# A change to a kernel

A Trainium2 kernel in raw Bass. Each change is traced through the code before it is run; then its result is given, and at the end why.

## The inputs

The reference program's inputs, by name, type and shape:

~~~text
L0_attn_x: float32 [8, 512, 128]
L0_attn_w_qkv: float32 [384, 128]
L0_attn_w_out: float32 [128, 128]
L0_attn_b_out: float32 [128]
L0_ffn_gate_w: float32 [8, 128]
L0_ffn_w1: float32 [8, 128, 352]
L0_ffn_w2: float32 [8, 352, 128]
L0_ffn_w3: float32 [8, 128, 352]
L0_ffn_sw1: float32 [128, 192]
L0_ffn_sw2: float32 [192, 128]
L0_ffn_sw3: float32 [128, 192]
L0_c: float32 [8, 128]
L0_wmod: float32 [128, 768]
L1_attn_wq_lat: float32 [128, 32]
L1_attn_wk_lat: float32 [128, 32]
L1_attn_wv_lat: float32 [128, 32]
L1_attn_wq_heads: float32 [32, 128]
L1_attn_wk_heads: float32 [32, 128]
L1_attn_wv_heads: float32 [32, 128]
L1_attn_w_proj: float32 [128, 128]
L1_attn_b_proj: float32 [128]
L1_ffn_Wr: float32 [128, 8]
L1_ffn_W1: float32 [8, 128, 128]
L1_ffn_W2: float32 [8, 128, 128]
L1_c: float32 [8, 128]
L1_wmod: float32 [128, 768]
~~~

## The kernel

This version passes the check below. Parts that the changes do not touch are left out, as marked.

~~~python
from contextlib import ExitStack
import numpy as np
import concourse.bass as bass
from concourse import mybir
F32 = mybir.dt.float32
BF16 = mybir.dt.bfloat16
U32 = mybir.dt.uint32
ALU = mybir.AluOpType
ACT = mybir.ActivationFunctionType
AX = mybir.AxisListType
NB, S, D = 8, 512, 128
NT = S // 128
N = 2 * NB
H, DH = 16, 8
E = 8
NG = H // 4
NSTK = 4
NES = 4
NMT = 2 * (2 * S) // 128 + E - 1
NXL = (NMT + 3) // 4
KA, KB = 6 * DH, 6 * DH + 3
MC, ML, MH = float(2.0 ** 43), -float(2.0 ** -3), -float(2.0 ** 83)
SC0 = float(128 ** (-0.5))
SC1 = float(1.0 / np.sqrt(8).astype(np.float32))
EPS = 1e-5
ONES = float(np.array([0x3F803F80], np.uint32).view(np.float32)[0])
# ... lines 27 to 31 left out
    def __init__(self, eng):
        self.eng, self.seen = eng, {}
    def wait_ge(self, sem, value):
        if self.seen.get(sem.name, 0) < value:
            self.eng.wait_ge(sem, value)
            self.seen[sem.name] = value
class Plan:
    LAG = {"PE": 0.33, "DVE": 0.16, "ACT": 0.18, "POOL": 0.1, "SP": 1.8}
    def __init__(self):
        self.work = {}
    def add(self, engine, key, weight, urgency, after=(), lag=None, mode="full", opens=0, closes=()):
        lag = self.LAG[engine] if lag is None else lag
        self.work[key] = (engine, weight, urgency, [a for a in after if a in self.work], lag, mode, opens, closes)
    @staticmethod
    def choose(banks, n, t):
        if n == 1:
            sets = [(b,) for b in banks]
        else:
            sets = [(b, b + 1) for b in banks if b + 1 in banks]
        return min(sets, key=lambda g: (max([t] + [banks[b] for b in g]), -g[0] if n == 1 else g[0]), default=None)
    def settle(self):
        nxt = {k: [] for k in self.work}
# ... lines 54 to 64 left out
        held, mode = {}, None
# ... lines 66 to 112 left out
SLACK, SWITCH = 0.05, 0.5
T_ON_DVE = [i >= N - 2 for i in range(N)]
def after_t(i):
    return ("t_rv" if T_ON_DVE[i] else "t_res", i)
def d_on_dve(i, e):
    return i == N - 1 and e % 2 == 1
def weighed(i, e):
    return ("d_wv" if d_on_dve(i, e) else "d_wt", i, e)
def plan():
    p = Plan()
    add = p.add
    def load(name, urgency, lag, cost=0.6):
        add("SP", ("ld", name), cost, urgency, lag=lag)
# ... lines 126 to 155 left out
    for i in range(N):
# ... lines 157 to 176 left out
        add("PE", ("p_v", i), 0.95, i + 0.15, [x, ("ld", f"w{l}"), ("pv", i - 2, NG - 1, NT - 1)], opens=1)
        add("ACT", ("p_vs", i), 0.49, i + 0.15, [("p_v", i), ("c_pool",), ("pv", i - 2, NG - 1, NT - 1)], closes=[("p_v", i)])
# ... lines 179 to 240 left out
        if big:
# ... lines 242 to 244 left out
            add("POOL", ("r_hx", i), 2.6, u, [("f_norm", i), ("t_gt", i), ("m_st", 0)] + [("r_sc", q - 1, t) for t in range(8)])
# ... lines 246 to 255 left out
        if big and i % 2:
# ... lines 257 to 261 left out
            add("DVE", ("rr_pos", q), 2.15, u, [("rr_a", q), ("g_ga", 2 * q - 3, NT - 1)])
            add("DVE", ("rr_tex", q), 0.95, u, [("rr_pos", q), ("x_reg", q - 2, 1)])
            for t in range(8):
                add("POOL", ("r_sc", q, t), 1.6, u, [("rr_pos", q), ("r_hx", i - (t < NT)), ("c_h",), ("x_ld", q - 2, NXL - 1)], lag=2.5)
            u = i + 2.6
            for h in range(2):
                for j in range(12 * h, 12 if h == 0 else NMT):
                    if j % 12 == 0:
                        add("PE", ("x_reg", q, h), 0.8, u, [("rr_tex", q), ("x_dn", q - (h == 0), NMT - 1 if h == 0 else 11)])
                    L = j // 4
                    u = i + 2.6 + 2.0 * j / NMT
                    if j % 4 == 0:
                        n = min(4, NMT - j)
                        add("SP", ("x_ld", q, L), 0.45, u - 0.2, [("r_sc", q, t) for t in range(8)]
# ... lines 276 to 282 left out
                    for c in range(2):
                        add("PE", ("x_up", q, j, c), 0.59, u, [("x_hst", q, L), ("x_reg", q, h), ("ld", f"f{2 * c + 1}"), ("x_gate",) + j2, ("x_ht",) + j2], opens=1)
# ... lines 285 to 294 left out
            for c in range(2):
# ... lines 296 to 298 left out
                for t in range(NT):
                    n2 = (i0, t - 2) if t > 1 else (i0 - 1, t + 2)
                    add("POOL", ("g_ga", i0, t), 2.2, u, [("x_st", q, L) for L in range(NXL)] + [("g_w",) + n2], lag=2.5)
                    add("DVE", ("g_w", i0, t), 0.58, u, [("g_ga", i0, t), ("g_x", i0 - 1), ("m_st", 1)])
                add("POOL", ("g_x", i0), 2.6, u, [("g_w", i0, NT - 1), ("g_gc", i0), ("s_x", i0)])
        if not big:
            u = i + 2.35
            add("DVE", ("d_comb", i), 0.43, u, [("f_idx", i)])
            add("PE", ("d_turn", i), 0.2, u, [("d_comb", i)], opens=1)
            add("ACT", ("d_cc", i), 0.16, u, [("d_turn", i), ("d_cst", i - 1)], closes=[("d_turn", i)])
            add("SP", ("d_cst", i), 0.4, u, [("d_cc", i)], lag=1.2)
            for e in range(E):
                u = i + 2.35 + 0.11 * e
                e2 = (i, e - 2) if e > 1 else (i - 1, E - 2 + e)
                e3 = (i, e - 3) if e > 2 else (i - 1, E - 3 + e)
                old = [("s_dn", NB - 1), ("s_gate", NB - 1, 0), ("s_gate", NB - 1, 1)] + [("r_sc", NB // 2 - 1, t) for t in range(8)]
                add("SP", ("d_cb", i, e), 0.5, u - 0.1, [("d_cst", i), weighed(*e3)] + old, lag=3.0)
# ... lines 316 to 318 left out
                if d_on_dve(i, e):
                    add("DVE", ("d_wv", i, e), 0.6, u, [("d_sq", i, e), ("d_cb", i, e)])
                else:
                    add("POOL", ("d_wt", i, e), 1.3, u, [("d_sq", i, e), ("d_cb", i, e)])
                add("PE", ("d_dn", i, e), 0.92, u, [weighed(i, e), ("ld", "r2")] + ([("d_dn", i, e - 1)] if e else [("s_x", NB - 1), ("d_x", i - 1)]),
                    opens=int(e == 0))
            add("DVE", ("d_y", i), 0.61, u, [("d_dn", i, E - 1), ("t_gt", i), ("d_x", i - 1)], closes=[("d_dn", i, 0)])
            if i == N - 1:
                add("DVE", ("d_xv", i), 0.6, u, [("d_y", i), after_t(i)])
                add("POOL", ("d_out", i), 0.9, u, [("d_xv", i)])
            else:
                add("POOL", ("d_x", i), 1.3, u, [("d_y", i), after_t(i)])
                add("POOL", ("d_out", i), 0.9, u, [("d_x", i)])
    return p.settle()
def program(nc, xin, cT, wm, w0, wf1, wf3, wf2, w1, wr1, wr2, bo, out):
    ctx = ExitStack()
    with ctx:
        def sb(name, shape, dt=F32):
            return ctx.enter_context(nc.sbuf_tensor(name, shape, dt))
        def dram(name, shape, dt=F32):
            return nc.dram_tensor(name, shape, dt, kind="Internal").ap()
        X = sb("X", [128, NB * NT, D])
# ... lines 341 to 346 left out
        r2 = sb("r2", [128, E, 128])
# ... lines 348 to 350 left out
        ident = sb("ident", [128, 128])
# ... lines 352 to 355 left out
        QS = [sb(f"QS{i}", [128, 4, S], BF16) for i in range(NSTK)]
        KS = [sb(f"KS{i}", [128, 4, S], BF16) for i in range(NSTK)]
        VS = [sb(f"VS{i}", [128, NT, H, 16]) for i in range(2)]
        ES = [sb(f"ES{i}", [128, 2, S]) for i in range(NES)]
        US = [sb(f"US{i}", [128, S]) for i in range(2)]
        OT = sb("OT", [128, S])
        DR = sb("DR", [128, S])
        DC = sb("DC", [128, 2, 64])
# ... lines 364 to 375 left out
        GT = [sb(f"GT{i}", [128, 4, 128]) for i in range(2)]
        GC = sb("GC", [128, 128])
        hx = [sb(f"hx{i}", [128, NT, D]) for i in range(2)]
# ... lines 379 to 382 left out
        gr = [sb(f"gr{i}", [128, D]) for i in range(4)]
# ... lines 384 to 386 left out
        pos = [sb(f"pos{i}", [128, 2, 8], U32) for i in range(2)]
# ... lines 388 to 396 left out
        before = sb("before", [128, 128], BF16)
        onesb = sb("onesb", [128, 128], BF16)
        lg = sb("lg", [128, 6, NT, E])
        comb = sb("comb", [128, E, NT])
# ... lines 401 to 405 left out
        hd = [sb(f"hd{i}", [128, S]) for i in range(2)]
# ... lines 407 to 410 left out
        yS = sb("yS", [128, NT, 128])
        cb = [sb("cb", [128, S])[:, :]] + [x[:, :, :].rearrange("p t f -> p (t f)") for x in hx]
        cbt = sb("cbt", [32, 128])
        psum = ctx.enter_context(nc.psum_tensor("ps", [128, 8, 512], F32))
# ... lines 415 to 418 left out
        d_c = [dram(f"d_c{i}", [E, S]) for i in range(NB)]
        d_r = [dram(f"d_r{i}", [H, S]) for i in range(N)]
        d_g = dram("d_g", [2, NB, 4, 128])
        d_h = [dram(f"d_h{i}", [NMT * 128, D]) for i in range(2)]
        d_y = [dram(f"d_y{i}", [NMT * 128, D]) for i in range(NB // 2)]
# ... lines 424 to 428 left out
        todo, bank, emptied, _ = plan()
        DMAS = {"stack": (4, 12), "max_st": (2, 1), "max_ld": (4, 2), "u_st": (2, 1), "u_ld": (1, 2), "t_st": (1, 1),
                "t_ld": (1, 1), "t_gt": (2, 1), "x_ld": (1, 1), "x_st": (2, 1), "g_gc": (1, 1), "m_st": (2, 1), "d_cst": (1, 1), "d_cb": (3, 1), "m_ld": (2, 2)}
# ... lines 432 to 436 left out
        for k in total:
            if k not in DMAS and k not in ("ld", "p_store", "r_sc", "g_ga", "d_out", "c_h", "c_code"):
                s[k] = ctx.enter_context(nc.semaphore(k))
        for k, (slots, _) in DMAS.items():
            for m in range(slots):
                s[k, m] = ctx.enter_context(nc.semaphore(f"{k}{m}"))
        for name in [k[1] for k in todo["SP"] if k[0] == "ld"] + ["c_h", "c_code", "out"]:
            s["ld", name] = ctx.enter_context(nc.semaphore(f"ld_{name}"))
        for n in range(2):
            s["p_store", n] = ctx.enter_context(nc.semaphore(f"p_store{n}"))
            s["r_sc", n] = ctx.enter_context(nc.semaphore(f"r_sc{n}"))
        for name in ("t_mul", "r_hm", "rstd_a"):
            s[name] = ctx.enter_context(nc.semaphore(name))
        rstd_a = {u: n + 1 for n, u in enumerate(u for u in todo["POOL"] if u[0] in ("p_rstd", "f_rstd"))}
        for n in range(4):
            s["g_ga", n] = ctx.enter_context(nc.semaphore(f"g_ga{n}"))
        def on(*k):
            if k[0] == "ld":
                return s[k], 16
            if k[0] == "p_store":
                return s["p_store", k[2]], 48 * (k[1] + 1)
            if k[0] in DMAS:
                slots, n = DMAS[k[0]]
                return s[k[0], (nth[k] - 1) % slots], 16 * n * ((nth[k] - 1) // slots + 1)
            return s[k[0]], nth[k]
        def slot(*k):
            return s[k[0], (nth[k] - 1) % DMAS[k[0]][0]]
        def ps(*k):
            return psum[:, bank[k][0], :]
        def ps2(*k):
            b0, b1 = bank[k]
            return psum[:, b0:b1 + 1:b1 - b0, :]
        def tile_before(p, j, n):
            m = NMT * p + j - n
            return m // NMT, m % NMT
        block = ctx.enter_context(nc.Block())
        @block.tensor
        def _(eng):
# ... lines 475 to 477 left out
            def open_banks(u):
                q.wait_ge(*on("c_ps"))
                for k in emptied[u]:
                    q.wait_ge(*on(*k))
            for u in todo["PE"]:
# ... lines 483 to 563 left out
                elif k == "pv":
# ... lines 565 to 570 left out
                    for a in range(4):
                        ex = ("expo", i, g // 2, g % 2, j, a // 2)
                        q.wait_ge(*on(*ex))
                        mm = eng.matmul(psum[32 * a:32 * a + 16, b, q0:S], VS[i % 2][:, j, 4 * g + a, :],
# ... lines 575 to 661 left out
                elif k == "d_up":
# ... lines 663 to 665 left out
                    open_banks(u)
                    eng.matmul(ps(*u), r1[:, e, :], hF[i % 2][:, :], start=True, stop=True).then_inc(s["d_up"], 1)
                elif k == "d_turn":
                    i = u[1]
                    q.wait_ge(*on("d_comb", i))
                    open_banks(u)
                    eng.transpose(ps(*u)[0:32, 0:128], comb[:, :, :].rearrange("p e t -> p (e t)"), ident[:, :]).then_inc(s[k], 1)
                elif k == "d_dn":
                    i, e = u[1:]
                    q.wait_ge(*on(*weighed(i, e)))
                    q.wait_ge(*on("ld", "r2"))
                    if e == 0:
                        open_banks(u)
                    for t in range(NT):
                        mm = eng.matmul(ps("d_dn", i, 0)[:, 128 * t:128 * t + 128], hd[e % 2][:, 128 * t:128 * t + 128], r2[:, e, :],
                                        start=(e == 0 and t == 0), stop=(e == E - 1), skip_group_check=True)
                    mm.then_inc(s["d_dn"], 1)
        @block.vector
        def _(eng):
            q = Queue(eng)
            own = ctx.enter_context(nc.semaphore("own"))
            n_own = 0
            for u in todo["DVE"]:
# ... lines 689 to 735 left out
                elif k in ("p_stats", "f_stats"):
# ... lines 737 to 742 left out
                    else:
                        q.wait_ge(*on("g_x", i - NB))
# ... lines 745 to 895 left out
                    eng.tensor_scalar(yS[:, :, :], ps("s_dn", i).rearrange("p (t f) -> p t f", t=NT), 0.5, None,
                                      ALU.mult).then_inc(s[k], 1)
# ... lines 898 to 971 left out
                        q.wait_ge(*on("x_ht", *tile_before(p, j, 2)))
                    eng.scalar_tensor_tensor(out=hdx[m][:, :], in0=tx[m][:, :], scalar=1.0, in1=ps("x_up", p, j, 0)[:, 0:352],
                                             op0=ALU.add, op1=ALU.mult).then_inc(s[k], 1)
# ... lines 975 to 979 left out
                    eng.tensor_tensor(hdx[m][:, :], ps("x_up", p, j, 1)[:, 0:352], hdx[m][:, :], ALU.mult).then_inc(s[k], 1)
                elif k == "x_y":
                    p, j = u[1:]
                    L = NXL * p + j // 4
# ... lines 984 to 988 left out
                    eng.tensor_copy(ys[L % 2][:, j % 4, :], ps("x_dn", p, j)[:, 0:128]).then_inc(s[k], 1)
# ... lines 990 to 1004 left out
                elif k == "d_comb":
# ... lines 1006 to 1013 left out
                    if i > NB:
                        q.wait_ge(*on("d_turn", i - 1))
                    eng.tensor_tensor(comb[:, :, :].rearrange("p e t -> p t e"), lg[:, 4, :, :], lg[:, 5, :, :], ALU.add).then_inc(s[k], 1)
# ... lines 1017 to 1024 left out
                elif k == "d_wv":
                    i, e = u[1:]
                    q.wait_ge(*on("d_sq", i, e))
                    q.wait_ge(*on("d_cb", i, e))
                    eng.tensor_tensor(hd[e % 2][:, :], hd[e % 2][:, :], cb[(E * i + e) % 3], ALU.mult).then_inc(s[k], 1)
                elif k == "d_y":
                    i = u[1]
                    q.wait_ge(*on("d_dn", i, E - 1))
                    q.wait_ge(*on("t_gt", i))
                    if i > NB:
                        q.wait_ge(*on("d_x", i - 1))
                    else:
                        q.wait_ge(s["s_x"], 2 * NB)
                    eng.tensor_tensor(yS[:, :, :], ps("d_dn", i, 0).rearrange("p (t f) -> p t f", t=NT),
                                      GT[i % 2][:, 3:4, :].broadcast_to([128, NT, 128]), ALU.mult).then_inc(s[k], 1)
                elif k == "d_xv":
                    i, b = u[1], u[1] % NB
                    xs = X[:, NT * b:NT * b + NT, :]
                    q.wait_ge(*on("d_y", i))
                    eng.tensor_tensor(xs, xs, yS[:, :, :], ALU.add).then_inc(s[k], 1)
        @block.scalar
        def _(eng):
            q = Queue(eng)
            for u in todo["ACT"]:
# ... lines 1049 to 1094 left out
                elif k == "p_vs":
                    i = u[1]
                    q.wait_ge(s["c_pool"], 18)
                    if i >= 2:
                        q.wait_ge(*on("pv", i - 2, NG - 1, NT - 1))
                    q.wait_ge(*on("p_v", i))
                    eng.activation(VS[i % 2][:, :, :, 0:8], ps("p_v", i).rearrange("p (t h d) -> p t h d", t=NT, h=H),
# ... lines 1102 to 1123 left out
                    eng.activation(US[g % 2][:, :], ps("pv", i, g, 0), ACT.Copy).then_inc(s[k], 1)
# ... lines 1125 to 1149 left out
                        q.wait_ge(*on("x_gate", *tile_before(p, j, 2)))
                    q.wait_ge(*on("x_up", p, j, 0))
                    eng.activation(tx[(NMT * p + j) % 2][:, :], ps("x_up", p, j, 0)[:, 0:352], ACT.Tanh, scale=0.5).then_inc(s[k], 1)
# ... lines 1153 to 1155 left out
                        q.wait_ge(*on("x_dn", *tile_before(p, j, 2)))
                    q.wait_ge(*on("x_ht", p, j))
                    eng.activation(hxT[(NMT * p + j) % 2][:, :], ps("x_ht", p, j)[:, 0:384], ACT.Copy).then_inc(s[k], 1)
# ... lines 1159 to 1166 left out
                elif k == "d_cc":
                    i = u[1]
                    if i > NB:
                        q.wait_ge(*on("d_cst", i - 1))
                    q.wait_ge(*on("d_turn", i))
                    eng.activation(cbt[:, :], ps("d_turn", i)[0:32, 0:128], ACT.Copy).then_inc(s[k], 1)
        @block.gpsimd
        def _(eng):
            q = Queue(eng)
            c_pool = s["c_pool"]
            for u in todo["POOL"]:
# ... lines 1178 to 1251 left out
                elif k == "r_sc":
                    p, t8 = u[1:]
# ... lines 1254 to 1258 left out
                    for c in range(2):
                        eng.indirect_dma_start(
                            out=d_h[p % 2][:, :], out_offset=bass.IndirectOffsetOnAxis(ap=pos[p % 2][:, c, t8:t8 + 1], axis=0),
                            in_=hx[t8 // NT][:, t8 % NT, :], in_offset=None,
                            bounds_check=NMT * 128 - 1).then_inc(s["r_sc", p % 2], 16)
# ... lines 1264 to 1272 left out
                elif k == "g_ga":
                    i, t = u[1:]
                    n, p, t8 = NT * i + t, i // 2, NT * (i % 2) + t
                    for L in range(NXL - 2, NXL):
# ... lines 1277 to 1279 left out
                    for c in range(2):
                        m = 2 * (n % 2) + c
                        eng.indirect_dma_start(
                            out=gr[m][:, :], out_offset=None, in_=d_y[p][:, :],
                            in_offset=bass.IndirectOffsetOnAxis(ap=pos[p % 2][:, c, t8:t8 + 1], axis=0),
                            bounds_check=NMT * 128 - 1).then_inc(s["g_ga", m], 16)
# ... lines 1286 to 1295 left out
                elif k == "d_wt":
                    i, e = u[1:]
                    q.wait_ge(*on("d_sq", i, e))
                    q.wait_ge(*on("d_cb", i, e))
                    eng.tensor_tensor(hd[e % 2][:, :], hd[e % 2][:, :], cb[(E * i + e) % 3], ALU.mult).then_inc(s[k], 1)
                elif k == "d_x":
                    i, b = u[1], u[1] % NB
                    xs = X[:, NT * b:NT * b + NT, :]
                    q.wait_ge(*on("d_y", i))
                    q.wait_ge(*on(*after_t(i)))
                    eng.tensor_tensor(xs, xs, yS[:, :, :], ALU.add).then_inc(s[k], 1)
                elif k == "d_out":
                    i, b = u[1], u[1] % NB
                    if i < N - 1:
                        q.wait_ge(*on("d_x", i))
# ... lines 1311 to 1314 left out
        def _(eng):
# ... lines 1316 to 1321 left out
            for u in todo["SP"]:
# ... lines 1323 to 1326 left out
                elif k == "c_code":
                    q.wait_ge(s["c_pool"], 22)
# ... lines 1329 to 1393 left out
                elif k == "t_gt":
# ... lines 1395 to 1397 left out
                    if i >= 2:
# ... lines 1399 to 1401 left out
                        else:
                            q.wait_ge(*on("d_y", i - 2))
# ... lines 1404 to 1431 left out
                elif k == "d_cst":
                    i = u[1]
                    q.wait_ge(*on("d_cc", i))
                    eng.dma_start(d_c[i - NB].rearrange("e (t c) -> (e t) c", t=NT), cbt[:, :]).then_inc(slot(*u), 16)
                elif k == "d_cb":
                    i, e = u[1:]
                    n = E * (i - NB) + e
                    q.wait_ge(*on("d_cst", i))
                    if n >= 3:
                        q.wait_ge(*on(*weighed((n - 3) // E + NB, (n - 3) % E)))
                    else:
                        q.wait_ge(s["r_sc", 1], 512)
                    eng.dma_start(cb[(E * i + e) % 3], d_c[i - NB][e].partition_broadcast(128)).then_inc(slot(*u), 16)
# ... lines 1445 to 1451 left out
def kernel(**inputs):
# ... lines 1453 to 1458 left out
    def cols(w, n):
        out = _np.zeros((128, n), w.dtype)
        out[:w.shape[0], :w.shape[1]] = w
        return out
# ... lines 1463 to 1473 left out
    def up(w, s):
        return _np.concatenate([w.transpose(1, 0, 2).reshape(128, 8 * 352), s], 1)
    def down(w, s):
        out = _np.zeros((26, 128, 128), w.dtype)
        a = _np.zeros((8, 384, 128), w.dtype)
        a[:, :352] = w
        out[:24] = a.reshape(24, 128, 128)
        b = _np.zeros((256, 128), w.dtype)
        b[:192] = s
        out[24:] = b.reshape(2, 128, 128)
        return out.transpose(1, 0, 2)
# ... lines 1485 to 1499 left out
    for name, a in args.items():
        a = _np.ascontiguousarray(a)
        arrays[name] = a
        aps.append(nc.dram_tensor(name, a.shape, _mybir.dt.from_np(a.dtype), kind="ExternalInput").ap())
    o = nc.dram_tensor("y", (8, 512, 128), _mybir.dt.float32, kind="ExternalOutput").ap()
# ... lines 1505 to 1508 left out
~~~

## The check

Each version is built for the chip and then run in the instruction-level simulator with its race detector on. The run must end, and the outputs must be finite and agree with the reference within bounds. A version can fail by a data race, a semaphore race, a deadlock, NaN or inf, wrong values, a read of memory that it has not written, or a refusal by the build. The simulator fills memory that was never written with NaN and refuses most reads of bytes that still belong to an earlier tile. The race detector takes semaphore waits and drains, with what follows from them, as order. Queue order serves between TensorE's matmuls and transposes, except in the row-tile case below; on another engine it does not order a compute instruction's write after an earlier compute instruction's read, whatever the distance. It also counts as data races, when nothing orders them, two engines on one PSUM bank and 32-partition quadrant, reads included; two matmuls from different row tiles of one tiling mode into one bank and quadrant; and two Pool instructions in which different Q7 cores both read or both write the same 16 partitions, the cores being counted from each operand's start partition. A wait on an engine's compute instruction covers its earlier compute instructions. Most reads of SBUF or PSUM bytes last written under another tensor's name are refused, padding included.

## Change 1, to the kernel above

~~~diff
--- before.py
+++ after.py
@@ -35,13 +35,15 @@
         if self.seen.get(sem.name, 0) < value:
             self.eng.wait_ge(sem, value)
             self.seen[sem.name] = value
+SHIFT = {"t": -0.22, "s": 0.97, "p": -0.17, "stack": -0.17, "pv": 0.11, "f": 0.54, "d": 0.83, "x": 1.14, "max": -0.29, "r": 0.15, "rr": 0.15, "u": -0.06}
 class Plan:
-    LAG = {"PE": 0.33, "DVE": 0.16, "ACT": 0.18, "POOL": 0.1, "SP": 1.8}
+    LAG = {"PE": 0.43, "DVE": 0.26, "ACT": 0.28, "POOL": 0.2, "SP": 1.8}
     def __init__(self):
         self.work = {}
     def add(self, engine, key, weight, urgency, after=(), lag=None, mode="full", opens=0, closes=()):
         lag = self.LAG[engine] if lag is None else lag
-        self.work[key] = (engine, weight, urgency, [a for a in after if a in self.work], lag, mode, opens, closes)
+        urgency += SHIFT.get(key[0].split("_")[0], 0.0)
+        self.work[key] = (engine, weight, urgency, after, lag, mode, opens, closes)
     @staticmethod
     def choose(banks, n, t):
         if n == 1:
@@ -50,6 +52,7 @@
             sets = [(b, b + 1) for b in banks if b + 1 in banks]
         return min(sets, key=lambda g: (max([t] + [banks[b] for b in g]), -g[0] if n == 1 else g[0]), default=None)
     def settle(self):
+        self.work = {k: (*v[:3], [a for a in v[3] if a in self.work], *v[4:]) for k, v in self.work.items()}
         nxt = {k: [] for k in self.work}
         left, ready = {}, {}
         cands = {e: [] for e in self.LAG}
@@ -110,14 +113,11 @@
                     cands[self.work[n][0]].append(n)
         assert sum(map(len, todo.values())) == len(self.work)
         return todo, bank, emptied, max(free.values())
-SLACK, SWITCH = 0.05, 0.5
+SLACK, SWITCH = 0.05, 0.1
+SPREAD = 2.3, 2.2
 T_ON_DVE = [i >= N - 2 for i in range(N)]
 def after_t(i):
     return ("t_rv" if T_ON_DVE[i] else "t_res", i)
-def d_on_dve(i, e):
-    return i == N - 1 and e % 2 == 1
-def weighed(i, e):
-    return ("d_wv" if d_on_dve(i, e) else "d_wt", i, e)
 def plan():
     p = Plan()
     add = p.add
@@ -174,8 +174,8 @@
             add("ACT", ("p_mid", i, n), 0.52, u, [("p_sub", i, n)])
             add("POOL", ("p_lo", i, n), 1.16, u, [("p_mid", i, n)])
             add("SP", ("p_store", i, n), 1.9, u, [("p_lo", i, n)])
-        add("PE", ("p_v", i), 0.95, i + 0.15, [x, ("ld", f"w{l}"), ("pv", i - 2, NG - 1, NT - 1)], opens=1)
-        add("ACT", ("p_vs", i), 0.49, i + 0.15, [("p_v", i), ("c_pool",), ("pv", i - 2, NG - 1, NT - 1)], closes=[("p_v", i)])
+        add("PE", ("p_v", i), 0.95, i + 0.15, [x, ("ld", f"w{l}"), ("pv", i - 3, NG - 1, NT - 1)], opens=1)
+        add("ACT", ("p_vs", i), 0.49, i + 0.15, [("p_v", i), ("c_pool",), ("pv", i - 3, NG - 1, NT - 1)], closes=[("p_v", i)])
         for f in range(2):
             add("SP", ("stack", i, f), 6.3, i + 0.2 + 0.1 * f,
                 [("p_store", i, 0), ("p_store", i, 1), ("c_ks",), ("bscore", i - 2, f, 1, NT - 1, 1)], lag=4.9)
@@ -242,7 +242,7 @@
             q = i // 2
             u = i + 2.4
             add("DVE", ("r_keep", i), 0.25, u, [("f_idx", i), ("rr_pos", (i - 1) // 2 if i % 2 == 0 else -1), ("g_w", 2 * q - 3, NT - 1)])
-            add("POOL", ("r_hx", i), 2.6, u, [("f_norm", i), ("t_gt", i), ("m_st", 0)] + [("r_sc", q - 1, t) for t in range(8)])
+            add("POOL", ("r_hx", i), 2.6, u, [("f_norm", i), ("t_gt", i), ("m_st", 0)] + [("r_sc", q - 1, 7, 1)])
             for n in range(2):
                 u = i + 2.4 + 0.15 * n
                 add("PE", ("s_up", i, n, 0), 0.9, u, [("f_ht", i), ("ld", "f1"), ("s_dn", i - 1), ("s_gate", i - 1, n)], opens=1)
@@ -259,20 +259,23 @@
             add("DVE", ("rr_oh", q), 0.14, u, [("r_keep", i - 1), ("r_keep", i)])
             add("PE", ("rr_mm", q), 0.3, u, [("rr_oh", q)], opens=1)
             add("DVE", ("rr_a", q), 0.91, u, [("rr_mm", q)], closes=[("rr_mm", q)])
-            add("DVE", ("rr_pos", q), 2.15, u, [("rr_a", q), ("g_ga", 2 * q - 3, NT - 1)])
+            add("DVE", ("rr_pos", q), 2.15, u, [("rr_a", q), ("g_ga", 2 * q - 3, NT - 1, 1)])
             add("DVE", ("rr_tex", q), 0.95, u, [("rr_pos", q), ("x_reg", q - 2, 1)])
+            last = ("rr_pos", q)
             for t in range(8):
-                add("POOL", ("r_sc", q, t), 1.6, u, [("rr_pos", q), ("r_hx", i - (t < NT)), ("c_h",), ("x_ld", q - 2, NXL - 1)], lag=2.5)
+                for c in range(2):
+                    add("POOL", ("r_sc", q, t, c), 1.28, u, [last, ("rr_pos", q), ("r_hx", i - (t < NT)), ("c_h",), ("x_ld", q - 2, NXL - 1)], lag=2.1)
+                    last = ("r_sc", q, t, c)
             u = i + 2.6
             for h in range(2):
                 for j in range(12 * h, 12 if h == 0 else NMT):
                     if j % 12 == 0:
-                        add("PE", ("x_reg", q, h), 0.8, u, [("rr_tex", q), ("x_dn", q - (h == 0), NMT - 1 if h == 0 else 11)])
+                        add("PE", ("x_reg", q, h), 2.0, u, [("rr_tex", q), ("x_dn", q - (h == 0), NMT - 1 if h == 0 else 11)])
                     L = j // 4
                     u = i + 2.6 + 2.0 * j / NMT
                     if j % 4 == 0:
                         n = min(4, NMT - j)
-                        add("SP", ("x_ld", q, L), 0.45, u - 0.2, [("r_sc", q, t) for t in range(8)]
+                        add("SP", ("x_ld", q, L), 0.45, u - 0.2, [last]
                             + [("x_turn", q, L - 1) if L else ("x_turn", q - 1, NXL - 1)], lag=3.1)
                         add("PE", ("x_turn", q, L), 0.11 * n, u - 0.15, [("x_ld", q, L), ("x_up", q, j - 5, 1) if L > 1 else ("x_up", q - 1, NMT - 4 if L == 0 else NMT - 1, 1)], opens=1)
                         add("ACT", ("x_hst", q, L), 0.06 + 0.11 * n, u - 0.15,
@@ -280,8 +283,11 @@
                              ("m_st", 1)], closes=[("x_turn", q, L)])
                     j1 = (q, j - 1) if j else (q - 1, NMT - 1)
                     j2 = (q, j - 2) if j > 1 else (q - 1, NMT - 2 + j)
+                    beside = i + SPREAD[0] + SPREAD[1] * j / NMT
+                    k = int(32 * (beside % 1))
                     for c in range(2):
-                        add("PE", ("x_up", q, j, c), 0.59, u, [("x_hst", q, L), ("x_reg", q, h), ("ld", f"f{2 * c + 1}"), ("x_gate",) + j2, ("x_ht",) + j2], opens=1)
+                        add("PE", ("x_up", q, j, c), 0.59, u, [("x_hst", q, L), ("x_reg", q, h), ("ld", f"f{2 * c + 1}"), ("x_gate",) + j2, ("x_ht",) + j2]
+                            + [("score", int(beside), k // 16, k // 4 % 4, k % 4)], opens=1)
                     add("ACT", ("x_th", q, j), 0.36, u, [("x_up", q, j, 0), ("x_gate",) + j2])
                     add("DVE", ("x_gate", q, j), 0.42, u, [("x_th", q, j), ("x_ht",) + j2], closes=[("x_up", q, j, 0)])
                     add("DVE", ("x_mul", q, j), 0.42, u, [("x_gate", q, j), ("x_up", q, j, 1)], closes=[("x_up", q, j, 1)])
@@ -298,36 +304,38 @@
                 add("SP", ("g_gc", i0), 0.6, u - 0.3, [("m_st", 0), ("g_x", i0 - 1)], lag=5.0)
                 for t in range(NT):
                     n2 = (i0, t - 2) if t > 1 else (i0 - 1, t + 2)
-                    add("POOL", ("g_ga", i0, t), 2.2, u, [("x_st", q, L) for L in range(NXL)] + [("g_w",) + n2], lag=2.5)
-                    add("DVE", ("g_w", i0, t), 0.58, u, [("g_ga", i0, t), ("g_x", i0 - 1), ("m_st", 1)])
+                    n1 = (i0, t - 1) if t else (i0 - 1, NT - 1)
+                    for k in range(2):
+                        add("POOL", ("g_ga", i0, t, k), 1.28, u, [("x_st", q, L) for L in range(NXL)] + [last, ("g_ga",) + n1 + (1,), ("g_w",) + n2], lag=2.1)
+                        last = ("g_ga", i0, t, k)
+                    add("DVE", ("g_w", i0, t), 0.58, u, [last, ("g_x", i0 - 1), ("m_st", 1)])
                 add("POOL", ("g_x", i0), 2.6, u, [("g_w", i0, NT - 1), ("g_gc", i0), ("s_x", i0)])
         if not big:
             u = i + 2.35
-            add("DVE", ("d_comb", i), 0.43, u, [("f_idx", i)])
-            add("PE", ("d_turn", i), 0.2, u, [("d_comb", i)], opens=1)
-            add("ACT", ("d_cc", i), 0.16, u, [("d_turn", i), ("d_cst", i - 1)], closes=[("d_turn", i)])
-            add("SP", ("d_cst", i), 0.4, u, [("d_cc", i)], lag=1.2)
+            add("DVE", ("d_comb", i), 0.43, u, [("f_idx", i), ("d_y", i - 2, E - 1)])
             for e in range(E):
                 u = i + 2.35 + 0.11 * e
                 e2 = (i, e - 2) if e > 1 else (i - 1, E - 2 + e)
-                e3 = (i, e - 3) if e > 2 else (i - 1, E - 3 + e)
-                old = [("s_dn", NB - 1), ("s_gate", NB - 1, 0), ("s_gate", NB - 1, 1)] + [("r_sc", NB // 2 - 1, t) for t in range(8)]
-                add("SP", ("d_cb", i, e), 0.5, u - 0.1, [("d_cst", i), weighed(*e3)] + old, lag=3.0)
+                e1 = (i, e - 1) if e else (i - 1, E - 1)
+                old = [("s_dn", NB - 1), ("s_gate", NB - 1, 0), ("s_gate", NB - 1, 1)]
                 add("PE", ("d_up", i, e), 0.88, u, [("f_ht", i), ("ld", "r1"), ("d_sq",) + e2, ("d_dn",) + e2] + old, opens=1)
                 add("ACT", ("d_relu", i, e), 0.49, u, [("d_up", i, e), ("d_sq",) + e2] + old, closes=[("d_up", i, e)])
                 add("DVE", ("d_sq", i, e), 0.6, u, [("d_relu", i, e), ("d_dn",) + e2] + old)
-                if d_on_dve(i, e):
-                    add("DVE", ("d_wv", i, e), 0.6, u, [("d_sq", i, e), ("d_cb", i, e)])
+                add("PE", ("d_dn", i, e), 0.92, u, [("d_sq", i, e), ("ld", "r2"), ("d_comb", i), ("d_add", i, e - 2), ("d_x", i - 1)], opens=1)
+                if e == 0:
+                    add("DVE", ("d_y", i, e), 0.61, u, [("d_dn", i, e), ("d_comb", i), ("d_x", i - 1)], closes=[("d_dn", i, e)])
                 else:
-                    add("POOL", ("d_wt", i, e), 1.3, u, [("d_sq", i, e), ("d_cb", i, e)])
-                add("PE", ("d_dn", i, e), 0.92, u, [weighed(i, e), ("ld", "r2")] + ([("d_dn", i, e - 1)] if e else [("s_x", NB - 1), ("d_x", i - 1)]),
-                    opens=int(e == 0))
-            add("DVE", ("d_y", i), 0.61, u, [("d_dn", i, E - 1), ("t_gt", i), ("d_x", i - 1)], closes=[("d_dn", i, 0)])
+                    add("DVE", ("d_y", i, e), 0.61, u, [("d_dn", i, e), ("d_add", i, e - 1), ("d_add",) + (i - 1, E - 1)],
+                        closes=[("d_dn", i, e)])
+                    if (i, e) == (N - 1, E - 1):
+                        add("DVE", ("d_av", i), 0.6, u, [("d_y", i, e), ("d_add", i, e - 1)])
+                    else:
+                        add("POOL", ("d_add", i, e), 1.3, u, [("d_y", i, e), ("d_y", i, 0)])
             if i == N - 1:
-                add("DVE", ("d_xv", i), 0.6, u, [("d_y", i), after_t(i)])
+                add("DVE", ("d_xv", i), 1.2, u, [("d_av", i), ("t_gt", i), after_t(i)])
                 add("POOL", ("d_out", i), 0.9, u, [("d_xv", i)])
             else:
-                add("POOL", ("d_x", i), 1.3, u, [("d_y", i), after_t(i)])
+                add("POOL", ("d_x", i), 2.6, u, [("d_add", i, E - 1), ("t_gt", i), after_t(i)])
                 add("POOL", ("d_out", i), 0.9, u, [("d_x", i)])
     return p.settle()
 def program(nc, xin, cT, wm, w0, wf1, wf3, wf2, w1, wr1, wr2, bo, out):
@@ -355,7 +363,7 @@
         half = sb("half", [128, NT])
         QS = [sb(f"QS{i}", [128, 4, S], BF16) for i in range(NSTK)]
         KS = [sb(f"KS{i}", [128, 4, S], BF16) for i in range(NSTK)]
-        VS = [sb(f"VS{i}", [128, NT, H, 16]) for i in range(2)]
+        VS = [sb(f"VS{i}", [128, NT, H, 16]) for i in range(3)]
         ES = [sb(f"ES{i}", [128, 2, S]) for i in range(NES)]
         US = [sb(f"US{i}", [128, S]) for i in range(2)]
         OT = sb("OT", [128, S])
@@ -397,7 +405,7 @@
         before = sb("before", [128, 128], BF16)
         onesb = sb("onesb", [128, 128], BF16)
         lg = sb("lg", [128, 6, NT, E])
-        comb = sb("comb", [128, E, NT])
+        comb = [sb(f"comb{i}", [128, NT, E]) for i in range(2)]
         m8 = sb("m8", [128, NT, 8])
         i8 = sb("i8", [128, NT, 8], U32)
         if8 = sb("if8", [128, NT, 8])
@@ -409,14 +417,12 @@
         hxT = [sb(f"hxT{i}", [128, 384]) for i in range(2)]
         yT = sb("yT", [128, NT, 128])
         yS = sb("yS", [128, NT, 128])
-        cb = [sb("cb", [128, S])[:, :]] + [x[:, :, :].rearrange("p t f -> p (t f)") for x in hx]
-        cbt = sb("cbt", [32, 128])
+        ya = sb("ya", [128, NT, 128])
         psum = ctx.enter_context(nc.psum_tensor("ps", [128, 8, 512], F32))
         d_q = [dram(f"d_q{i}", [3, DH, H * S], BF16) for i in range(N)]
         d_k = [dram(f"d_k{i}", [3, DH, H * S], BF16) for i in range(N)]
         d_m = [[dram(f"d_m{i}_{f}", [3, 32, 128], BF16) for f in range(2)] for i in range(N)]
         d_u = [dram(f"d_u{i}", [NG, 128, S]) for i in range(N)]
-        d_c = [dram(f"d_c{i}", [E, S]) for i in range(NB)]
         d_r = [dram(f"d_r{i}", [H, S]) for i in range(N)]
         d_g = dram("d_g", [2, NB, 4, 128])
         d_h = [dram(f"d_h{i}", [NMT * 128, D]) for i in range(2)]
@@ -428,7 +434,7 @@
                [cv[0:NB, :, :], xn[1][0:NB, :, :], ys[1][0:NB, :, :]]]
         todo, bank, emptied, _ = plan()
         DMAS = {"stack": (4, 12), "max_st": (2, 1), "max_ld": (4, 2), "u_st": (2, 1), "u_ld": (1, 2), "t_st": (1, 1),
-                "t_ld": (1, 1), "t_gt": (2, 1), "x_ld": (1, 1), "x_st": (2, 1), "g_gc": (1, 1), "m_st": (2, 1), "d_cst": (1, 1), "d_cb": (3, 1), "m_ld": (2, 2)}
+                "t_ld": (1, 1), "t_gt": (2, 1), "x_ld": (1, 1), "x_st": (2, 1), "g_gc": (1, 1), "m_st": (2, 1), "m_ld": (2, 2)}
         nth, total = {}, {}
         for e in todo:
             for k in todo[e]:
@@ -571,7 +577,7 @@
                     for a in range(4):
                         ex = ("expo", i, g // 2, g % 2, j, a // 2)
                         q.wait_ge(*on(*ex))
-                        mm = eng.matmul(psum[32 * a:32 * a + 16, b, q0:S], VS[i % 2][:, j, 4 * g + a, :],
+                        mm = eng.matmul(psum[32 * a:32 * a + 16, b, q0:S], VS[i % 3][:, j, 4 * g + a, :],
                                         ES[(2 * (NT * (NG * i + g) + j) + a // 2) % NES][:, a % 2, 0:S - q0],
                                         start=(j == 0), stop=(j == NT - 1), skip_group_check=True)
                     mm.then_inc(s["pv"], 1)
@@ -665,20 +671,14 @@
                     q.wait_ge(*on("ld", "r1"))
                     open_banks(u)
                     eng.matmul(ps(*u), r1[:, e, :], hF[i % 2][:, :], start=True, stop=True).then_inc(s["d_up"], 1)
-                elif k == "d_turn":
-                    i = u[1]
-                    q.wait_ge(*on("d_comb", i))
-                    open_banks(u)
-                    eng.transpose(ps(*u)[0:32, 0:128], comb[:, :, :].rearrange("p e t -> p (e t)"), ident[:, :]).then_inc(s[k], 1)
                 elif k == "d_dn":
                     i, e = u[1:]
-                    q.wait_ge(*on(*weighed(i, e)))
+                    q.wait_ge(*on("d_sq", i, e))
                     q.wait_ge(*on("ld", "r2"))
-                    if e == 0:
-                        open_banks(u)
+                    open_banks(u)
                     for t in range(NT):
-                        mm = eng.matmul(ps("d_dn", i, 0)[:, 128 * t:128 * t + 128], hd[e % 2][:, 128 * t:128 * t + 128], r2[:, e, :],
-                                        start=(e == 0 and t == 0), stop=(e == E - 1), skip_group_check=True)
+                        mm = eng.matmul(ps(*u)[:, 128 * t:128 * t + 128], hd[e % 2][:, 128 * t:128 * t + 128], r2[:, e, :],
+                                        start=True, stop=True)
                     mm.then_inc(s["d_dn"], 1)
         @block.vector
         def _(eng):
@@ -741,7 +741,7 @@
                     elif i < NB:
                         q.wait_ge(*on("ld", f"x{b}"))
                     else:
-                        q.wait_ge(*on("g_x", i - NB))
+                        q.wait_ge(s["g_x"], 2 * (i - NB + 1))
                     for t in range(NT):
                         ins = eng.bn_stats(st6[:, w, t, :], X[:, NT * b + t, :])
                     ins.then_inc(own, 1)
@@ -1011,9 +1011,7 @@
                     ins.then_inc(own, 1)
                     n_own += 1
                     q.wait_ge(own, n_own)
-                    if i > NB:
-                        q.wait_ge(*on("d_turn", i - 1))
-                    eng.tensor_tensor(comb[:, :, :].rearrange("p e t -> p t e"), lg[:, 4, :, :], lg[:, 5, :, :], ALU.add).then_inc(s[k], 1)
+                    eng.tensor_tensor(comb[i % 2][:, :, :], lg[:, 4, :, :], lg[:, 5, :, :], ALU.add).then_inc(s[k], 1)
                 elif k == "d_sq":
                     i, e = u[1:]
                     q.wait_ge(*on("d_relu", i, e))
@@ -1022,26 +1020,38 @@
                     else:
                         q.wait_ge(*on("d_dn", i - (e < 2), (e - 2) % E))
                     eng.tensor_tensor(hd[e % 2][:, :], tt[e % 2][:, :], tt[e % 2][:, :], ALU.mult).then_inc(s[k], 1)
-                elif k == "d_wv":
+                elif k == "d_y":
                     i, e = u[1:]
-                    q.wait_ge(*on("d_sq", i, e))
-                    q.wait_ge(*on("d_cb", i, e))
-                    eng.tensor_tensor(hd[e % 2][:, :], hd[e % 2][:, :], cb[(E * i + e) % 3], ALU.mult).then_inc(s[k], 1)
-                elif k == "d_y":
-                    i = u[1]
-                    q.wait_ge(*on("d_dn", i, E - 1))
-                    q.wait_ge(*on("t_gt", i))
-                    if i > NB:
-                        q.wait_ge(*on("d_x", i - 1))
+                    yv = ps("d_dn", i, e).rearrange("p (t f) -> p t f", t=NT)
+                    cb = comb[i % 2][:, :, e].unsqueeze(2).broadcast_to([128, NT, 128])
+                    q.wait_ge(*on("d_dn", i, e))
+                    q.wait_ge(*on("d_comb", i))
+                    if e == 0:
+                        if i > NB:
+                            q.wait_ge(s["d_x"], 2 * (i - NB))
+                        eng.tensor_tensor(ya[:, :, :], yv, cb, ALU.mult).then_inc(s[k], 1)
                     else:
-                        q.wait_ge(s["s_x"], 2 * NB)
-                    eng.tensor_tensor(yS[:, :, :], ps("d_dn", i, 0).rearrange("p (t f) -> p t f", t=NT),
-                                      GT[i % 2][:, 3:4, :].broadcast_to([128, NT, 128]), ALU.mult).then_inc(s[k], 1)
+                        n = 7 * (i - NB) + e - 1
+                        if n:
+                            q.wait_ge(s["d_add"], n)
+                        else:
+                            q.wait_ge(s["s_x"], 2 * NB)
+                        eng.tensor_tensor(yS[:, :, :], yv, cb, ALU.mult).then_inc(s[k], 1)
+                elif k == "d_av":
+                    i = u[1]
+                    q.wait_ge(*on("d_y", i, E - 1))
+                    q.wait_ge(*on("d_add", i, E - 2))
+                    eng.tensor_tensor(ya[:, :, :], ya[:, :, :], yS[:, :, :], ALU.add).then_inc(s[k], 1)
                 elif k == "d_xv":
                     i, b = u[1], u[1] % NB
                     xs = X[:, NT * b:NT * b + NT, :]
-                    q.wait_ge(*on("d_y", i))
-                    eng.tensor_tensor(xs, xs, yS[:, :, :], ALU.add).then_inc(s[k], 1)
+                    q.wait_ge(*on("d_av", i))
+                    q.wait_ge(*on("t_gt", i))
+                    eng.tensor_tensor(ya[:, :, :], ya[:, :, :], GT[i % 2][:, 3:4, :].broadcast_to([128, NT, 128]),
+                                      ALU.mult).then_inc(own, 1)
+                    n_own += 1
+                    q.wait_ge(own, n_own)
+                    eng.tensor_tensor(xs, xs, ya[:, :, :], ALU.add).then_inc(s[k], 1)
         @block.scalar
         def _(eng):
             q = Queue(eng)
@@ -1094,11 +1104,11 @@
                     eng.activation(sp[n][:, 1, :], sr[:, :], ACT.Copy).then_inc(s[k], 1)
                 elif k == "p_vs":
                     i = u[1]
-                    q.wait_ge(s["c_pool"], 18)
-                    if i >= 2:
-                        q.wait_ge(*on("pv", i - 2, NG - 1, NT - 1))
+                    q.wait_ge(s["c_pool"], 20)
+                    if i >= 3:
+                        q.wait_ge(*on("pv", i - 3, NG - 1, NT - 1))
                     q.wait_ge(*on("p_v", i))
-                    eng.activation(VS[i % 2][:, :, :, 0:8], ps("p_v", i).rearrange("p (t h d) -> p t h d", t=NT, h=H),
+                    eng.activation(VS[i % 3][:, :, :, 0:8], ps("p_v", i).rearrange("p (t h d) -> p t h d", t=NT, h=H),
                                    ACT.Copy).then_inc(s[k], 1)
                 elif k == "max_hi":
                     i, f = u[1:]
@@ -1164,12 +1174,6 @@
                         q.wait_ge(*on("d_sq", i - (e < 2), (e - 2) % E))
                     q.wait_ge(*on("d_up", i, e))
                     eng.activation(tt[e % 2][:, :], ps("d_up", i, e), ACT.Relu).then_inc(s[k], 1)
-                elif k == "d_cc":
-                    i = u[1]
-                    if i > NB:
-                        q.wait_ge(*on("d_cst", i - 1))
-                    q.wait_ge(*on("d_turn", i))
-                    eng.activation(cbt[:, :], ps("d_turn", i)[0:32, 0:128], ACT.Copy).then_inc(s[k], 1)
         @block.gpsimd
         def _(eng):
             q = Queue(eng)
@@ -1250,17 +1254,18 @@
                     eng.tensor_tensor(hx[i % 2][:, :, :], hx[i % 2][:, :, :], g[:, 1:2, :].broadcast_to([128, NT, 128]),
                                       ALU.add).then_inc(s[k], 1)
                 elif k == "r_sc":
-                    p, t8 = u[1:]
+                    p, t8, c = u[1:]
                     q.wait_ge(*on("rr_pos", p))
                     q.wait_ge(*on("r_hx", 2 * p + t8 // NT))
                     q.wait_ge(s["ld", "c_h"], 192)
                     if p >= 2:
                         q.wait_ge(*on("x_ld", p - 2, NXL - 1))
-                    for c in range(2):
-                        eng.indirect_dma_start(
-                            out=d_h[p % 2][:, :], out_offset=bass.IndirectOffsetOnAxis(ap=pos[p % 2][:, c, t8:t8 + 1], axis=0),
-                            in_=hx[t8 // NT][:, t8 % NT, :], in_offset=None,
-                            bounds_check=NMT * 128 - 1).then_inc(s["r_sc", p % 2], 16)
+                    if t8 or c:
+                        q.wait_ge(s["r_sc", p % 2], 256 * (p // 2) + 16 * (2 * t8 + c))
+                    eng.indirect_dma_start(
+                        out=d_h[p % 2][:, :], out_offset=bass.IndirectOffsetOnAxis(ap=pos[p % 2][:, c, t8:t8 + 1], axis=0),
+                        in_=hx[t8 // NT][:, t8 % NT, :], in_offset=None,
+                        bounds_check=NMT * 128 - 1).then_inc(s["r_sc", p % 2], 16)
                 elif k == "s_x":
                     i, b = u[1], u[1] % NB
                     q.wait_ge(*on("s_y", i))
@@ -1271,18 +1276,21 @@
                     xs = X[:, NT * b:NT * b + NT, :]
                     eng.tensor_tensor(xs, xs, yS[:, :, :], ALU.add).then_inc(s[k], 1)
                 elif k == "g_ga":
-                    i, t = u[1:]
+                    i, t, c = u[1:]
                     n, p, t8 = NT * i + t, i // 2, NT * (i % 2) + t
+                    m = 2 * (n % 2) + c
                     for L in range(NXL - 2, NXL):
                         q.wait_ge(*on("x_st", p, L))
                     if n >= 2:
                         q.wait_ge(*on("g_w", (n - 2) // NT, (n - 2) % NT))
-                    for c in range(2):
-                        m = 2 * (n % 2) + c
-                        eng.indirect_dma_start(
-                            out=gr[m][:, :], out_offset=None, in_=d_y[p][:, :],
-                            in_offset=bass.IndirectOffsetOnAxis(ap=pos[p % 2][:, c, t8:t8 + 1], axis=0),
-                            bounds_check=NMT * 128 - 1).then_inc(s["g_ga", m], 16)
+                    if c:
+                        q.wait_ge(s["g_ga", m - 1], 16 * (n // 2 + 1))
+                    elif n:
+                        q.wait_ge(s["g_ga", 2 * ((n - 1) % 2) + 1], 16 * ((n - 1) // 2 + 1))
+                    eng.indirect_dma_start(
+                        out=gr[m][:, :], out_offset=None, in_=d_y[p][:, :],
+                        in_offset=bass.IndirectOffsetOnAxis(ap=pos[p % 2][:, c, t8:t8 + 1], axis=0),
+                        bounds_check=NMT * 128 - 1).then_inc(s["g_ga", m], 16)
                 elif k == "g_x":
                     i = u[1]
                     q.wait_ge(*on("g_w", i, NT - 1))
@@ -1293,21 +1301,26 @@
                     q.wait_ge(s["s_x"], 2 * i + 2)
                     xs = X[:, NT * i:NT * i + NT, :]
                     eng.tensor_tensor(xs, xs, cv[:, :, :], ALU.add).then_inc(s[k], 1)
-                elif k == "d_wt":
+                elif k == "d_add":
                     i, e = u[1:]
-                    q.wait_ge(*on("d_sq", i, e))
-                    q.wait_ge(*on("d_cb", i, e))
-                    eng.tensor_tensor(hd[e % 2][:, :], hd[e % 2][:, :], cb[(E * i + e) % 3], ALU.mult).then_inc(s[k], 1)
+                    q.wait_ge(*on("d_y", i, e))
+                    n = 7 * (i - NB) + e - 1
+                    if n:
+                        q.wait_ge(s[k], n)
+                    eng.tensor_tensor(ya[:, :, :], ya[:, :, :], yS[:, :, :], ALU.add).then_inc(s[k], 1)
                 elif k == "d_x":
                     i, b = u[1], u[1] % NB
                     xs = X[:, NT * b:NT * b + NT, :]
-                    q.wait_ge(*on("d_y", i))
-                    q.wait_ge(*on(*after_t(i)))
-                    eng.tensor_tensor(xs, xs, yS[:, :, :], ALU.add).then_inc(s[k], 1)
+                    q.wait_ge(s["d_add"], 7 * (i - NB + 1))
+                    q.wait_ge(*on("t_gt", i))
+                    eng.tensor_tensor(ya[:, :, :], ya[:, :, :], GT[i % 2][:, 3:4, :].broadcast_to([128, NT, 128]),
+                                      ALU.mult).then_inc(s[k], 1)
+                    q.wait_ge(s[k], 2 * (i - NB) + 1)
+                    eng.tensor_tensor(xs, xs, ya[:, :, :], ALU.add).then_inc(s[k], 1)
                 elif k == "d_out":
                     i, b = u[1], u[1] % NB
                     if i < N - 1:
-                        q.wait_ge(*on("d_x", i))
+                        q.wait_ge(s["d_x"], 2 * (i - NB) + 2)
                     else:
                         q.wait_ge(*on("d_xv", i))
                     eng.dma_start(ov[:, NT * b:NT * b + NT, :], X[:, NT * b:NT * b + NT, :]).then_inc(s["ld", "out"], 16)
@@ -1325,7 +1338,7 @@
                     to, of = loads[u[1]]
                     eng.dma_start(to, of).then_inc(s[u], 16)
                 elif k == "c_code":
-                    q.wait_ge(s["c_pool"], 22)
+                    q.wait_ge(s["c_pool"], 23)
                     eng.dma_start(codeq[64:128, :], codeq[0:64, :]).then_inc(s["ld", k], 16)
                     eng.dma_start(codek[64:128, :], codek[0:64, :]).then_inc(s["ld", k], 16)
                 elif k == "c_h":
@@ -1400,7 +1413,7 @@
                             q.wait_ge(s["s_x"], 2 * (i - 1))
                             q.wait_ge(*on("r_hx", i - 2))
                         else:
-                            q.wait_ge(*on("d_y", i - 2))
+                            q.wait_ge(s["d_x"], 2 * (i - NB - 1))
                     eng.dma_start(GT[i % 2][:, :, :], d_g[l, b].partition_broadcast(128)).then_inc(slot(*u), 16)
                 elif k == "t_st":
                     i = u[1]
@@ -1429,19 +1442,6 @@
                     q.wait_ge(*on("x_y", p, 4 * L + n - 1))
                     eng.dma_start(d_y[p].rearrange("(a p) f -> p a f", p=128)[:, 4 * L:4 * L + n, :],
                                   ys[(NXL * p + L) % 2][:, 0:n, :]).then_inc(slot(*u), 16)
-                elif k == "d_cst":
-                    i = u[1]
-                    q.wait_ge(*on("d_cc", i))
-                    eng.dma_start(d_c[i - NB].rearrange("e (t c) -> (e t) c", t=NT), cbt[:, :]).then_inc(slot(*u), 16)
-                elif k == "d_cb":
-                    i, e = u[1:]
-                    n = E * (i - NB) + e
-                    q.wait_ge(*on("d_cst", i))
-                    if n >= 3:
-                        q.wait_ge(*on(*weighed((n - 3) // E + NB, (n - 3) % E)))
-                    else:
-                        q.wait_ge(s["r_sc", 1], 512)
-                    eng.dma_start(cb[(E * i + e) % 3], d_c[i - NB][e].partition_broadcast(128)).then_inc(slot(*u), 16)
                 elif k == "g_gc":
                     i = u[1]
                     q.wait_ge(*on("m_st", 0))
~~~

### Trace

1. Hunks in order.
   - `SHIFT`, `LAG`, `add` and `settle` change urgencies and lags; filtering of `after` moves from `add` to `settle`.
   - `SWITCH` changes and `SPREAD` is new; `d_on_dve` and `weighed` go.
   - `p_v`/`p_vs` look back three instead of two, and VS grows to three buffers.
   - `r_sc` and `g_ga` are split per c and chained; `x_up` gains a plan edge to a `score`.
   - The dense part drops `d_turn`, `d_cc`, `d_cst`, `d_cb`, `d_wt` and `d_wv`. `d_dn` opens a bank per expert, `d_y` weighs per expert, and `d_add`/`d_av` accumulate in the new `ya`. `comb` becomes two [128, NT, E] buffers.
   - Wait constants: `g_x` 2*(i-NB+1), `c_pool` 18 to 20 and 22 to 23, and `t_gt` now waits on `d_x`.

2. Filtering. Can a forward edge close a cycle and trip `assert sum(...)`? The new one is `("score", int(beside), ...)` with beside = i + 2.3 + 2.2*j/NMT. NMT = 16 + 7 = 23, so j = 22 gives i + 4.40.
   - q=0 (i=1) reaches 5, and q=1 (i=3) reaches 7, both layer 0.
   - q=2 (i=5) reaches 9, whose X comes from `g_x` 1, in q=0.
   - q=3 (i=7) reaches 11, whose X comes from `g_x` 3, in q=1.
   Every data edge goes back to a lower q. The index k = int(32*frac) is 0..31, giving (0..1, 0..3, 0..3); a key not present is filtered. No printed edge closes a cycle. `settle` is partly left out.

3. VS. `p_vs` i writes VS[i%3] after `pv` i-3: i=3 writes slot 0 after pv 0; i=15 writes slot 0 after pv 12. `pv` reads VS[i%3]. Who writes columns 8:16 of VS[2]? The memsets are left out. The shift of c_code from 22 to 23 fits one more increment from a loop over VS; p_vs moving to 20 fits a larger margin, or two increments per buffer, in which case 23 might be one short. This cannot be closed from printed lines and remains a small risk. A wait of 20 is at most the 23 waited for by c_code.

4. `r_sc`. Before scatter 2*t8+c, the Pool queue waits for 256*(p//2) + 16*(2*t8+c). p=0: the second scatter waits 16, the last (t8=7, c=1) 240. p=3 uses semaphore 1: base 256, last wait 496, final 512. The 16 scatters of one p add 256, so each wait is a full completion of all earlier ones, and the chain through `last` keeps that Pool order. The first scatter of p=2 waits for `x_ld` p-2, which follows those scatters in the plan. No intermediate count is relied on.

5. `g_ga`. n=0,c=0 waits on no earlier gather; n=0,c=1 waits sem 0 >= 16; n=1,c=0 waits sem 1 >= 16; n=1,c=1 waits sem 2 >= 16; n=2,c=0 waits sem 3 >= 16 and `g_w` of n=0. Last, n=31: c=0 waits sem 1 >= 16*(30//2+1) = 256, c=1 waits sem 2 >= 256. Each semaphore receives 16 per n of its parity, 256 in all. The counts agree. `n1` in the plan chains the gathers across images.

6. `g_x` wait. Is 2*(i-NB+1) reachable? At i=15 it asks 16, so `g_x` must increment twice in each of eight runs. The printed tail adds cv to X with `.then_inc(s[k], 1)`; the multiply with GC is left out, but four missing lines and weight 2.6, twice the 1.3 of a single Pool op, fit a first increment. The new wait then covers the X write itself.

7. `comb`. `d_comb` i writes comb[i%2], last read by `d_y` i-2 on the same Vector queue. Queue order does not order that write after the read. Is there a wait? `q.wait_ge(own, n_own)` just before waits on a Vector instruction issued after `d_y` i-2 (plan edge `("d_y", i - 2, E - 1)`), and such a wait covers earlier Vector instructions. That closes it. Shapes: lg[:, 4] is [128, NT, E], as is comb; comb[:, :, e] broadcasts to [128, 4, 128].

8. `d_dn`. Four matmuls write 128 columns each into one bank with start=True. The Trainium skill's PSUM page says that first_mm clears the written-bits of the bank and not the data; each group is one matmul, so nothing is lost. `open_banks(u)` waits for the closers. `d_sq` waits for `d_dn` e-2 before rewriting hd[e%2]. `d_y` has one PSUM input and one SBUF input, and its output is in SBUF: legal.

9. `ya` and `yS`. i=8: `d_y` 0 writes ya, `d_y` 1 writes yS after s_x 16. `d_add` 1 has n=0 and waits `d_y` 1, which covers `d_y` 0 if that is earlier on Vector. Their urgencies and `d_dn` urgencies rise with e, and both depend on `d_x` i-1 in the plan, so that order is expected. `d_y` 2 waits d_add >= 1, `d_add` 2 likewise. i=8 ends at 7. i=9: `d_y` 0 waits d_x >= 2, `d_y` 1 waits d_add >= 7. i=15: `d_y` 7 waits 55; `d_add` 6 is number 49+6 = 55; `d_av` replaces the eighth expert's add. Both buffers are written before they are read.

10. `d_x`. It waits d_add >= 7*(i-NB+1), `t_gt`, then its own 2*(i-NB)+1, and adds to X. The dropped `after_t` wait: could X race with `t_rv` at i=14? d_add follows d_y, d_dn, d_sq, d_relu, d_up and `f_ht` i, which comes from the normalised X after t. Transitively ordered. `d_out` waits 2*(i-NB)+2, the second increment. `d_xv` waits own between its two operations.

11. GT. `t_gt` i waits d_x >= 2*(i-NB-1): i=10 asks 2, i=15 asks 12, which is `d_x` 13 complete. The last reader is covered. Does the plan hold the edge? The `t_gt` entry is left out. If it names `("d_y", i-2)`, that key no longer exists and is filtered, so SP could queue `t_gt` early and stall; if it names `d_x` it holds. Open.

12. `d_y` (8,1) waits s_x 16 while its plan edges no longer name `("s_x", NB-1)`. Is there a cycle? `old` puts `s_dn` 7 before `d_up` 8. `d_y` (8,1) has urgency 8+2.46+0.83 = 11.29. The s entries shift by 0.97, and those printed for i=7 begin near 7+2.4+0.97 = 10.4, so `s_y` and `s_x` of 7 should come earlier, with the up/relu/sq/dn chain in between. A hang is possible only with an unusual order. Not shown.

13. Space. VS +4096, ya +2048, comb +128, cb -2048, cbt -512: +3712 bytes per partition. The total cannot be formed. The removed blocks take their semaphores along; no printed wait names them.

14. Weighing. Every printed count and hazard closes. What remains is in left-out lines: the plan edge of `t_gt`, the loose s_x edge (both a hang), the c_pool counts and the space total. The riskiest new access is `d_y` overwriting yS, which `q.wait_ge(s["d_add"], n)` closes. The forecast is a pass, with a deadlock as the main alternative.

Verdict before the run: it passes the check (chance of passing: 68 in 100).

### Result

The version passed the check. It also gave the right result on a Trainium2 chip.

## Why change 1 passed

A near version failed with a data race:

~~~text
RaceCondition: Single-core race (core 0)
READ(X) without proper synchronization with prior op WRITE(X) which is Pool instruction #131, but this READ is only synchronized with Pool instructions through #130.
Prior Instruction I-17965 :  PL TensorTensor wait:S[g_x]>=1 out=[dt.float32@X_set:[[4096, 128], [1, 512]]] in=[dt.float32@X_set:[[4096, 128], [1, 512]], dt.float32@cv_set:[[512, 128], [1, 512]]] op=AluOpType.add  update:S[g_x]++1
Current Instruction I-12191 : DVE BNStats wait:S[g_x]>=1 out=[dt.float32@st6_set:[[48, 128], [1, 6]]] in=[dt.float32@X_set:[[4096, 128], [1, 128]]] 
~~~

From that version to this one:

~~~diff
--- before.py
+++ after.py
@@ -36,10 +36,12 @@
             self.eng.wait_ge(sem, value)
             self.seen[sem.name] = value
+SHIFT = {"t": -0.22, "s": 0.97, "p": -0.17, "stack": -0.17, "pv": 0.11, "f": 0.54, "d": 0.83, "x": 1.14, "max": -0.29, "r": 0.15, "rr": 0.15, "u": -0.06}
 class Plan:
-    LAG = {"PE": 0.33, "DVE": 0.16, "ACT": 0.18, "POOL": 0.1, "SP": 1.8}
+    LAG = {"PE": 0.43, "DVE": 0.26, "ACT": 0.28, "POOL": 0.2, "SP": 1.8}
     def __init__(self):
         self.work = {}
     def add(self, engine, key, weight, urgency, after=(), lag=None, mode="full", opens=0, closes=()):
         lag = self.LAG[engine] if lag is None else lag
+        urgency += SHIFT.get(key[0].split("_")[0], 0.0)
         self.work[key] = (engine, weight, urgency, after, lag, mode, opens, closes)
     @staticmethod
@@ -112,6 +114,6 @@
         assert sum(map(len, todo.values())) == len(self.work)
         return todo, bank, emptied, max(free.values())
-SLACK, SWITCH = 0.05, 0.5
-SPREAD = 2.4, 2.2
+SLACK, SWITCH = 0.05, 0.1
+SPREAD = 2.3, 2.2
 T_ON_DVE = [i >= N - 2 for i in range(N)]
 def after_t(i):
@@ -303,6 +305,7 @@
                 for t in range(NT):
                     n2 = (i0, t - 2) if t > 1 else (i0 - 1, t + 2)
+                    n1 = (i0, t - 1) if t else (i0 - 1, NT - 1)
                     for k in range(2):
-                        add("POOL", ("g_ga", i0, t, k), 1.28, u, [("x_st", q, L) for L in range(NXL)] + [last, ("g_w",) + n2], lag=2.1)
+                        add("POOL", ("g_ga", i0, t, k), 1.28, u, [("x_st", q, L) for L in range(NXL)] + [last, ("g_ga",) + n1 + (1,), ("g_w",) + n2], lag=2.1)
                         last = ("g_ga", i0, t, k)
                     add("DVE", ("g_w", i0, t), 0.58, u, [last, ("g_x", i0 - 1), ("m_st", 1)])
@@ -739,5 +742,5 @@
                         q.wait_ge(*on("ld", f"x{b}"))
                     else:
-                        q.wait_ge(*on("g_x", i - NB))
+                        q.wait_ge(s["g_x"], 2 * (i - NB + 1))
                     for t in range(NT):
                         ins = eng.bn_stats(st6[:, w, t, :], X[:, NT * b + t, :])
~~~

The place that could most easily have broken is the layer-1 read of X after the Pool update `g_x`. `bn_stats` for image i reads X, which `eng.tensor_tensor(xs, xs, cv[:, :, :], ALU.add).then_inc(s[k], 1)` has just written. The message shows that add waiting `S[g_x]>=1` before its own increment, so `g_x` rises twice per image; the first incrementing instruction is not printed.

`on("g_x", i - NB)` returns `nth`, which counts work items. For image 8 it asks 1, which the first increment already meets. The near version failed exactly so: BNStats waited `S[g_x]>=1` and was synchronized only through Pool #130, while the add is #131.

This version has `q.wait_ge(s["g_x"], 2 * (i - NB + 1))`: 2 for image 8, 16 for image 15, the increment of the add itself. The rule, from the check's text, is that a wait on an engine's compute instruction covers its earlier compute instructions, not a later one.

The kernel before the change had the same short wait and passed. Likely its schedule gave Vector another wait on later Pool work; which one is not printed.

The trace in hindsight. The forecast was right. Step 6 decided it: it reached 16 for image 15 and tied the second increment to the X write. It took the first increment from a weight and four missing lines; the message's `S[g_x]>=1` on the add supports it. It did not say that the old wait asked half as much, and step 14 ranked the `yS` overwrite as riskiest instead.

Step 12 is false where it says `d_y` (8,1) has plan edges that "no longer name" `s_x`: that edge stood on `d_dn` with e == 0, and the old `d_y` never named it.

Steps 3, 11, 12 and 13 rested on left-out lines. The pass settles that the `c_pool` counts suffice, that neither plan doubt hangs, and that space fits. The other counts recompute: 496, 256, 55, 12, 3712.

To carry over. When one work item increments its semaphore twice, check each wait built from an item count such as `nth`, since it can be met by the first instruction. Recheck such waits when a change alters the schedule, as a wait that passed before may have been covered by another.
